# A change to a kernel

A Trainium2 kernel in raw Bass. Each change is traced through the code before it is run; then its result is given, and at the end why.

## The inputs

From the reference program:

~~~python
kernel_name = 'mk_seq_preln_d2_jaxref_r8_545c63'
~~~

The reference program's inputs, by name, type and shape:

~~~text
L0_attn_h_t: float32 [2, 1024, 128]
L0_attn_W_DQ: float32 [128, 32]
L0_attn_b_DQ: float32 [32]
L0_attn_W_UQ: float32 [32, 1024]
L0_attn_b_UQ: float32 [1024]
L0_attn_W_DKV: float32 [128, 32]
L0_attn_b_DKV: float32 [32]
L0_attn_W_UK: float32 [32, 1024]
L0_attn_b_UK: float32 [1024]
L0_attn_W_UV: float32 [32, 1024]
L0_attn_b_UV: float32 [1024]
L0_attn_W_QR: float32 [32, 256]
L0_attn_b_QR: float32 [256]
L0_attn_W_KR: float32 [128, 32]
L0_attn_b_KR: float32 [32]
L0_attn_W_O: float32 [1024, 128]
L0_attn_b_O: float32 [128]
L0_ffn_gate_w: float32 [8, 128]
L0_ffn_expert_gate: float32 [8, 352, 128]
L0_ffn_expert_up: float32 [8, 352, 128]
L0_ffn_expert_down: float32 [8, 128, 352]
L0_ffn_shared_gate: float32 [352, 128]
L0_ffn_shared_up: float32 [352, 128]
L0_ffn_shared_down: float32 [128, 352]
L1_attn_w_qkv: float32 [128, 384]
L1_attn_w_out: float32 [128, 128]
L1_ffn_Wr: float32 [128, 8]
L1_ffn_br: float32 [8]
L1_ffn_W1: float32 [8, 128, 128]
L1_ffn_b1: float32 [8, 128]
L1_ffn_W2: float32 [8, 128, 128]
L1_ffn_b2: float32 [8, 128]
~~~

## The kernel

This version passes the check below. Parts that the changes do not touch are left out, as marked.

~~~python
from contextlib import ExitStack
import numpy as np
import concourse.bass as bass
from concourse import mybir
ALU = mybir.AluOpType
ACT = mybir.ActivationFunctionType
AX_X = mybir.AxisListType.X
F32 = mybir.dt.float32
F32R = mybir.dt.float32r
BF16 = mybir.dt.bfloat16
I32 = mybir.dt.int32
P = 128
D = 128
B, S = 2, 1024
T = B * S
NT = T // P
TS = S // P
CH = 512
NCH = T // CH
TC = CH // P
EPS = 1e-5
H0, DK, DC, DR = 8, 128, 32, 32
NZ = 3 * DC + 2
NZM = NZ + 2
# ... lines 25 to 31 stand in the diff
FM = [128, 128, 96]
WCOLS = 2 * F0 + 3 * D
TOPK = 2
NB = TS * TOPK + E0 - 1
QUAD = 4
NQ = -(-NB // QUAD)
QUADS = [min(QUAD, NB - QUAD * g) for g in range(NQ)]
# ... lines 39 to 43 left out
HG = 4
U1 = B * (H1 // HG)
RS = 32
# ... lines 47 to 50 left out
for c in range(S // CH):
    j0 = c * TC
    ST1 += [(c, ((j, 0, CH),)) for j in range(j0 + 1)]
# ... lines 54 to 62 stand in the diff
        parts = [((i0, 0, P), (i0 + 2, P, 3 * P)), ((i0 + 1, 0, 2 * P),), ((i0 + 3, 0, CH),)]
# ... lines 64 to 80 left out
        self.sem, self.n = sem, 0
# ... lines 82 to 85 left out
def build(nc, d, out):
    with ExitStack() as ctx:
        def sb(name, shape, dt=F32):
            return ctx.enter_context(nc.sbuf_tensor(name, shape, dt))
        def sem(name):
# ... lines 91 to 101 stand in the diff
                  for n in ("to_experts", "of_experts"))
        xnT = sb("xnT", [P, T])
        stats = sb("stats", [P, NT, 6])
        mv = sb("mv", [P, NT, 2])
        lnv = sb("lnv", [P, 5, NT])
        ident = sb("ident", [P, P])
# ... lines 108 to 111 left out
        ones = sb("ones", [P, P])
# ... lines 113 to 117 left out
        e0, e1, e2 = H0 * 65, H0 * (65 + NZ), H0 * (65 + NZ + DC + 1)
        uk = early[:, 0:e0].rearrange("p (h n) -> p h n", h=H0)
        uq = early[:, e0:e1].rearrange("p (h n) -> p h n", h=H0)
        uv = early[:, e1:e2].rearrange("p (h n) -> p h n", h=H0)
# ... lines 122 to 139 stand in the diff
        key_stack1 = [stacks[:, i * HG * S:(i + 1) * HG * S].rearrange("p (r n) -> p r n", r=HG) for i in range(2)]
        query_stack1 = [cq[:, i * S:(i + 1) * S] for i in range(2)]
        cT = sb("cT", [P, 2, CH])
# ... lines 143 to 148 left out
        mx = [sb(f"mx{i}", [P, HG * TS]) for i in range(2)]
        mx_part = [sb(f"mx_part{i}", [P, HG * TS]) for i in range(2)]
        pt = sb("pt", [P, 8, CH])
        rden = sb("rden", [P, HG * TC])
        big = sb("big", [P, 2, TS, B, D])
# ... lines 154 to 175 left out
        qstage = [sb(f"qstage{i}", [P, TS, HG, RS], F32R) for i in range(2)]
# ... lines 177 to 182 stand in the diff
        norm = sb("norm", [P, 4, TC])
# ... lines 184 to 200 left out
        proj_in, zmap_in, vo_in = map(sem, ("proj_in", "zmap_in", "vo_in"))
        consts = sem("consts")
        identr_ok, ones_ok, fixed = sem("identr_ok"), sem("ones_ok"), sem("fixed")
        rows_fixed = sem("rows_fixed")
        ln_stats, ln_aggr, ln_var, ln_root, ln_step, ln_xn, ln_turn, ln_xT = map(
            sem, ("ln_stats", "ln_aggr", "ln_var", "ln_root", "ln_step", "ln_xn", "ln_turn", "ln_xT"))
# ... lines 207 to 219 stand in the diff
        x_load, y_store = ([sem(f"{n}{i}") for i in range(2)] for n in ("x_load", "y_store"))
        x_turn, xs_hi_ok, xs_lo_ok = map(sem, ("x_turn", "xs_hi_ok", "xs_lo_ok"))
        bg_mm, bu_mm, bsilu, bh_done, bh_turn, bh_T, by_mm, by_ok = map(
            sem, ("bg_mm", "bu_mm", "bsilu", "bh_done", "bh_turn", "bh_T", "by_mm", "by_ok"))
# ... lines 224 to 231 left out
        s1_mm, max1_done, m1_split, m1_turn, m1_rows = map(
            sem, ("s1_mm", "max1_done", "m1_split", "m1_turn", "m1_rows"))
        st1_mm, exp1_done, pv1_mm, ctx1_out = map(sem, ("st1_mm", "exp1_done", "pv1_mm", "ctx1_out"))
# ... lines 235 to 243 stand in the diff
        def _(sp):
# ... lines 245 to 266 left out
            for b in range(B):
                rows = xs[b].rearrange("(p r) n -> p (r n)", p=P)
# ... lines 269 to 271 left out
            def load(q):
# ... lines 273 to 277 left out
                rows = xs[b][g * QUAD * P:(g * QUAD + QUADS[g]) * P, :].rearrange("(k p) n -> p k n", p=P)
                sp.dma_start(blocks[:, q % 2, 0:QUADS[g], :], rows).then_inc(x_load[q % 2], 16)
            def store(q):
                b, g = q // NQ, q % NQ
                sp.wait_ge(by_ok, b * NB + g * QUAD + QUADS[g])
                rows = ys[b][g * QUAD * P:(g * QUAD + QUADS[g]) * P, :].rearrange("(k p) n -> p k n", p=P)
# ... lines 284 to 299 left out
        @block.gpsimd
# ... lines 301 to 307 stand in the diff
            nc.gpsimd.memset(mstage[:, :, :, 3 * DC:NZ].bitcast(F32), 1.0).then_inc(rows_fixed, 1)
# ... lines 309 to 358 stand in the diff
                                        ALU.subtract).then_inc(w_lo_ok, 1)
# ... lines 360 to 429 left out
        def _(act):
            def copy(dst, src):
                return nc.scalar.activation(dst, src, ACT.Copy)
# ... lines 433 to 462 left out
            def first_ckv(b):
                act.wait_ge(ckv_mm, b + 1)
                copy(ckv[:, :, b, 0:DC], ps[:, CKV_BANK, b * TS * DC:(b + 1) * TS * DC]
                     .rearrange("p (t n) -> p t n", n=DC)).then_inc(ckv_done, 1)
# ... lines 467 to 495 stand in the diff
                v = ps[:, PREP_BANKS[g], 0:4 * NZ].rearrange("p (h n) -> p h n", n=NZ)
                copy(zmap[0:DC, 4 * g:4 * g + 4, :], v[0:DC]).then_inc(prep_done, 1)
                copy(zmap[64:65, 4 * g:4 * g + 4, :], v[64:65]).then_inc(prep_done, 1)
# ... lines 499 to 520 left out
            first_ckv(1)
# ... lines 522 to 547 stand in the diff
            def gate_exps(b):
                act.wait_ge(gate_sub, b + 1)
                nc.scalar.activation(g8[:, 1, b * TS:(b + 1) * TS], g8[:, 0, b * TS:(b + 1) * TS], ACT.Exp).then_inc(gate_exp, 1)
            def shared_silu(c):
                for f in range(3):
                    n, m = 3 * c + f, FM[f]
                    act.wait_ge(eg_mm, n + 1)
# ... lines 555 to 573 stand in the diff
            shared_silu(0)
# ... lines 575 to 584 left out
            def front_qkv(c, t):
                i, b, bank = c % 2 * TC + t, c // 2, ps[:, FRONT_BANK, :]
# ... lines 587 to 624 left out
            def stack(u, pp, n):
                act.wait_ge(stack_turn, u * 4 + (n + 1))
                cols = slice(n // 2 * CH, (n // 2 + 1) * CH)
# ... lines 628 to 710 left out
        def _(pe):
            mm = nc.tensor.matmul
# ... lines 713 to 737 left out
            def first_z(k):
                h, c = k % HP, k // HP
# ... lines 740 to 844 stand in the diff
                ins = mm(ps[0:65, PREP_BANKS[g], r * NZ:(r + 1) * NZ], uk[:, h, :], uq[:, h, :], start=True, stop=True)
                if r == 3:
                    ins.then_inc(prep_mm, 1)
# ... lines 848 to 853 left out
            pe.wait_ge(prep_done, 4)
            pe.wait_ge(rows_fixed, N_ROWS_FIRST)
# ... lines 856 to 863 stand in the diff
                    first_z(2)
# ... lines 865 to 887 left out
                if n == 23:
                    make_z(1, 0, None)
                if n == 26:
# ... lines 891 to 939 stand in the diff
                    ins = nc.tensor.transpose(ps[:, XNT1_BANKS[c], t * P:(t + 1) * P], xn[:, c * TC + t, :], ident[:])
                ins.then_inc(ln_turn, 1)
# ... lines 942 to 978 left out
            pe.wait_ge(wm_in, 16)
# ... lines 980 to 986 stand in the diff
            pe.wait_ge(o_add, NCH)
# ... lines 988 to 1157 left out
                def piece(k, n):
                    if s and n < MX1_STEP[k]:
                        scores_max1(u + 1, 1 - pp, MX1_UPTO[k] - MX1_STEP[k] + n, False)
# ... lines 1161 to 1272 left out
        def _(dve):
# ... lines 1274 to 1304 left out
            def layer_norm(k, ready):
# ... lines 1306 to 1322 left out
                v.tensor_scalar(lnv[:, 3, :], lnv[:, 1, :], -0.5, 1.5, ALU.mult, ALU.add).then_inc(ln_step, 1)
                dve.wait_ge(ln_step, s + 4)
                v.tensor_tensor(lnv[:, 4, :], lnv[:, 2, :], lnv[:, 3, :], ALU.mult).then_inc(ln_step, 1)
# ... lines 1326 to 1332 stand in the diff
                cols, bank = slice(c * CH, (c + 1) * CH), CQ_BANKS[c]
                dve.wait_ge(cq_hi, c + 1)
                v.scalar_tensor_tensor(out=cq[DC:2 * DC, cols], in0=ps[DC:2 * DC, bank, :], scalar=bdq[DC:2 * DC, 0:1],
                                       in1=cq[DC:2 * DC, cols].bitcast(F32), op0=ALU.add,
                                       op1=ALU.subtract).then_inc(cq_lo, 1)
            def z_lo_part(u, pp, k):
                h, c = k % HP, k // HP
# ... lines 1340 to 1411 stand in the diff
            half_rstd(0, 0)
# ... lines 1413 to 1418 left out
            half_stats(0, 3)
# ... lines 1420 to 1427 stand in the diff
                    half_rstd(0, 1)
                if n == 8:
                    z_lo_part(0, 0, 2)
                if n == 10:
                    z_lo_part(0, 0, 3)
                if n == 15:
# ... lines 1434 to 1457 stand in the diff
                half_stats(1, c)
# ... lines 1459 to 1499 left out
            def slots(b):
                ts, o = slice(b * TS, (b + 1) * TS), 2 * P * b + TS * E0
                before = ps[:, ROUTE_BANK, o:o + TS * E0].rearrange("p (t e) -> p t e", e=E0)
                total = ps[:, ROUTE_BANK, o + TS * E0:o + TS * E0 + E0]
                used, start, end = (counts[:, j, :] for j in range(3))
# ... lines 1505 to 1805 left out
    uv, uvb = heads(a["L0_attn_W_UV"], a["L0_attn_b_UV"], DK)
# ... lines 1807 to 1856 left out
~~~

## The check

Each version is built for the chip and then run in the instruction-level simulator with its race detector on. The run must end, and the outputs must be finite and agree with the reference within bounds. A version can fail by a data race, a semaphore race, a deadlock, NaN or inf, wrong values, a read of memory that it has not written, or a refusal by the build. The simulator fills memory that was never written with NaN and refuses most reads of bytes that still belong to an earlier tile.

## Change 1, to the kernel above

~~~diff
--- before.py
+++ after.py
@@ -25,7 +25,9 @@
 HP = 2
 U0 = B * H0 // HP
 UH = H0 // HP
-K0 = (S // CH) * TS
+QH = S // CH
+HQ = HP * QH
+NPAIR = TS // 2
 SCALE0 = 1.0 / float(DK + DR) ** 0.5
 E0, F0 = 8, 352
 NE = E0 + 1
@@ -54,9 +56,27 @@
     ST1 += [(c, ((j0 + 1, 0, CH - P), (j0 + 3, CH - P, P))), (c, ((j0 + 2, 0, CH - 2 * P),))]
 K1 = len(ST1)
 K1_FIRST = [c for c, _ in ST1].index(1)
-MX0 = [(h, j, c) for c in range(S // CH) for j in range(TS) for h in range(HP)]
-MX0_STEP = 3
-Z0_SECOND, CTX0_BEFORE, CTX0_FIRST, TURN0_MAX, Z0_FIRST = (0, 1), 2, 10, (11, 11, 12, 13), (14, 15)
+MX0_FIRST = [(h, j, c) for c in range(QH) for j in range(TS) for h in range(HP)]
+MX0 = [(h, j, c) for c in range(QH) for h in range(HP) for j in range(TS)]
+NMX0 = len(MX0)
+def max_slots(u):
+    here = [(0, 4), (1, 2), (2, 5), (3, 5), (4, 4)] if u else [(0, 5), (1, 4), (2, 5), (3, 5), (4, 4)]
+    slots = [[] for _ in range(TS)]
+    n = NMX0 - sum(w for _, w in here)
+    for k, w in here:
+        for i in range(w):
+            slots[k].append((u + 1, n))
+            n += 1
+    assert n == NMX0
+    for k in range(5, TS):
+        slots[k] = [(u + 2, 4 * (k - 5) + i) for i in range(4)]
+    if u:
+        slots[1] = [None, None] + slots[1]
+    return [[p if p and p[0] < U0 else None for p in row] + [None] * (5 - len(row)) for row in slots]
+MAX0_AHEAD = 9
+Z0_AT = {0: (1, 2), 1: (1, 3), 3: (2, 0), 4: (2, 1)}
+TURN0_AT = {(5, 1): 0, (6, 0): 1, (6, 1): 2, (7, 0): 3}
+DEN0_AT = {3: 0, 5: 1, 7: 2}
 MX1 = []
 for i0, c in ((0, 0), (TC, 0), (TC, 1)):
     if c * TC == i0:
@@ -91,11 +111,11 @@
             return ctx.enter_context(nc.semaphore(name))
         ps = ctx.enter_context(nc.psum_tensor("ps", [P, 8, CH], F32))
         ps_wide, ps_pair, ps_ctx, ps_misc = ps[:, 0:4, :], ps[:, 4:6, :], ps[:, 6, :], ps[:, 7, :]
-        MAX0_BANKS, TURN0_BANKS, ST0_BANKS, CTX_BANK = (0, 1, 7), (2, 3), (4, 5), 6
+        MAX0_BANKS, TURN0_BANK, DEN_BANK, ST0_BANKS, CTX_BANK = (0, 1, 7), 2, 3, (4, 5), 6
         MAX1_BANKS, ST1_BANKS, TURN1_BANK = (0, 1), (2, 3, 4, 5), 7
         MAX0_BANKS_FIRST, MAX1_BANKS_FIRST = (4, 5, 7), MAX1_BANKS + ST1_BANKS
-        PREP_BANKS, VO_BANK, CKV_BANK = (0, 1), 7, 1
-        XNT_BANKS, CQ_BANKS, KV_BANKS, TURN0_BANKS_FIRST = (4, 5, 0, 0), (6, 0, 6, 6), (7, 1, 2, 3), (4, 5, 0, 1)
+        PREP_BANKS, VO_BANK, VO_BIAS_BANK, CKV_BANK, Z0_BANKS_FIRST = (0, 1), 6, 3, 1, (2, 3)
+        XNT_BANKS, CQ_BANKS, KV_BANKS, TURN0_BANKS_FIRST = (4, 5, 0, 0), (6, 0, 6, 6), (7, 1, 2, 3), (4, 5, 2, 3)
         x = sb("x", [P, NT, D])
         xn = sb("xn", [P, NT, D])
         xs, ys = ([nc.dram_tensor(f"{n}{b}", (NB * P, D), F32, kind="Internal").ap() for b in range(B)]
@@ -122,18 +142,16 @@
         wo = early[:, e2:].rearrange("p (h n) -> p h n", h=H0)
         v1 = early[:, 0:TS * B * H1 * (DH + 1)].rearrange("p (t b h w) -> p t b h w", t=TS, b=B, h=H1)
         zmap = sb("zmap", [65, H0, NZ])
-        zcur = sb("zcur", [65, HP, NZ])
         bo = sb("bo", [1, D])
-        vo = sb("vo", [P, 2, D])
-        vo_bias = sb("vo_bias", [1, D])
+        vo = sb("vo", [P, QH, 2, D])
+        vo_bias = sb("vo_bias", [P, D])
         a0, a1 = 4 * HP * S, 4 * HP * S + T
         rounded = sb("rounded", [P, a1 + HP * TS * NZM], F32R)
         cq = rounded[:, a0:a1]
         half = sb("half", [P, T])
         kvr = half[0:65, :]
         ao = half[:].rearrange("p (t b n) -> p t b n", t=TS, b=B)
-        ckv = sb("ckv", [P, TS, B, DC + 1])
-        ckv_cur = [sb(f"ckv_cur{i}", [P, TS, DC + 1]) for i in range(2)]
+        ckv = sb("ckv", [P, TS, B, DC])
         stacks = rounded[:, 0:a0]
         key_stack, query_stack = ([stacks[:, (2 * k + i) * HP * S:(2 * k + i + 1) * HP * S]
                                    .rearrange("p (h n) -> p h n", h=HP) for i in range(2)] for k in range(2))
@@ -177,6 +195,9 @@
         blocks = kstage[1][:].bitcast(F32).rearrange("p t h w -> p (t h w)").rearrange("p (q k n) -> p q k n", q=2, k=QUAD)
         spare = qstage[1][:].rearrange("p t h w -> p (t h w)")
         xs_hi, xs_lo = [x_hi, spare[:, 0:CH]], [x_lo[:], spare[:, CH:2 * CH]]
+        pair_sum = [[t.rearrange("p (i n) -> p i n", i=HQ)[:, i, :] for i in range(HQ)]
+                    for t in (xn[:].rearrange("p t n -> p (t n)"), xnT[:])]
+        ctxT = big[:].rearrange("p a t b n -> p (a t b n)").rearrange("p (b g c n) -> p b g c n", b=B, g=2, c=QH)
         rawqk = xn[:, TC:TC + 4, :].rearrange("p a n -> p (a n)").rearrange("p (k t n) -> p k t n", k=2, t=TS)
         zero = sb("zero", [P, 1])
         gelu_first = sb("gelu_first", [1, 1])
@@ -207,13 +228,13 @@
         prep_mm, prep_done = sem("prep_mm"), sem("prep_done")
         cq_mm, cq_hi, cq_lo, kv_mm, kv_done, ckv_mm, ckv_done = map(
             sem, ("cq_mm", "cq_hi", "cq_lo", "kv_mm", "kv_done", "ckv_mm", "ckv_done"))
-        zcur_ok, cq_copied, ckv_copied, ctx_T = map(sem, ("zcur_ok", "cq_copied", "ckv_copied", "ctx_T"))
-        ctx_turn, v_copied, ctx1_T, ctx1_turn = map(sem, ("ctx_turn", "v_copied", "ctx1_T", "ctx1_turn"))
+        cq_copied, ctx_T, pair_add, den_mm, bias_add = map(sem, ("cq_copied", "ctx_T", "pair_add", "den_mm", "bias_add"))
+        v_copied, ctx1_T, ctx1_turn = map(sem, ("v_copied", "ctx1_T", "ctx1_turn"))
         v_ones = sem("v_ones")
         z_mm, z_hi, z_lo, mx_ok, mx1_ok = map(sem, ("z_mm", "z_hi", "z_lo", "mx_ok", "mx1_ok"))
         s_mm, max_done, m_split, m_turn, m_rows = map(sem, ("s_mm", "max_done", "m_split", "m_turn", "m_rows"))
         st_mm, exp_done, pv_mm, ctx_out = map(sem, ("st_mm", "exp_done", "pv_mm", "ctx_out"))
-        o_turn, o_T, o_mm, o_add = map(sem, ("o_turn", "o_T", "o_mm", "o_add"))
+        o_mm, o_add = map(sem, ("o_mm", "o_add"))
         gate_mm, gate_step, gate_exp, gate_sub = map(sem, ("gate_mm", "gate_step", "gate_exp", "gate_sub"))
         chosen_in, count_mm, slot_ok, block_ok = map(sem, ("chosen_in", "count_mm", "slot_ok", "block_ok"))
         xs_zero, scattered = sem("xs_zero"), [sem(f"scattered{b}") for b in range(B)]
@@ -235,9 +256,21 @@
         o1_turn, o1_T, o1_mm, o1_add = map(sem, ("o1_turn", "o1_T", "o1_mm", "o1_add"))
         rt_mm, rt_step, idx_ok, chosen_ok, b2_ok = map(sem, ("rt_mm", "rt_step", "idx_ok", "chosen_ok", "b2_ok"))
         f_mm, gelu_done, y_mm, y_add = map(sem, ("f_mm", "gelu_done", "y_mm", "y_add"))
-        N_CONST = 4
+        N_CONST = 3
+        def z_bank(u, k):
+            return Z0_BANKS_FIRST[k % 2] if u == 0 or (u == 1 and k < 2) else TURN0_BANK
+        def max_bank(u, n):
+            return MAX0_BANKS_FIRST[n % 3] if u == 0 else MAX0_BANKS[((u - 1) * NMX0 + n) % 3]
+        def turn_bank(u, k):
+            return TURN0_BANKS_FIRST[k] if u == 0 else TURN0_BANK
+        def pt0(k, i):
+            return pt[:, HQ * (k % 2) + i, :]
+        def ctx_rows(pp, i):
+            h, c = i // QH, i % QH
+            g = HP * ((c + pp) % 2) + h
+            return slice(DC * g, DC * (g + 1))
         XT_BANK, FRONT_BANK, ROUTE_BANK, XNT1_BANKS = 7, 6, 6, (6, 7, 7, 4)
-        N_FIXED, N_ROWS_FIRST, N_ROWS = 2, 4, 6
+        N_FIXED, N_ROWS_FIRST, N_ROWS = 1, 4, 5
         PROJ_LOADS, ZMAP_LOADS, VO_LOADS, W0_LOADS, W1_LOADS = 5, 3, 3, 7, 8
         block = ctx.enter_context(nc.Block())
         @block.sync
@@ -301,7 +334,7 @@
         def _(pool):
             nc.gpsimd.memset(kvr[64:65, :], 1.0).then_inc(rows_fixed, 1)
             pool.wait_ge(rows_fixed, 1)
-            nc.gpsimd.memset(query_stack[0][96:NZ].bitcast(F32), 1.0).then_inc(rows_fixed, 1)
+            nc.gpsimd.memset(cq[96:NZ].bitcast(F32), 1.0).then_inc(rows_fixed, 1)
             pool.wait_ge(rows_fixed, 2)
             nc.gpsimd.memset(mstage[:, :, :, 0:3 * DC].bitcast(F32), 0.0).then_inc(rows_fixed, 1)
             pool.wait_ge(rows_fixed, 3)
@@ -309,50 +342,50 @@
             pool.wait_ge(rows_fixed, 4)
             nc.gpsimd.memset(key_stack[1][96:NZM].bitcast(F32), 1.0).then_inc(rows_fixed, 1)
             pool.wait_ge(rows_fixed, 5)
-            nc.gpsimd.memset(query_stack[1][96:NZ].bitcast(F32), 1.0).then_inc(rows_fixed, 1)
-            def first_copy_cq(pp, hf):
-                src = cq[0:3 * DC, hf * CH:(hf + 1) * CH]
-                nc.gpsimd.tensor_copy(query_stack[pp][0:3 * DC, :, hf * CH:(hf + 1) * CH],
+            def copy_cq(pp, b, hf):
+                cols = slice(hf * CH, (hf + 1) * CH)
+                src = cq[0:3 * DC, b * S + hf * CH:b * S + (hf + 1) * CH]
+                nc.gpsimd.tensor_copy(query_stack[pp][0:3 * DC, :, cols],
                                       src.unsqueeze(1).broadcast_to([3 * DC, HP, CH])).then_inc(cq_copied, 1)
             def second_norm_chunk(c):
                 for t in range(c * TC, (c + 1) * TC):
                     nc.gpsimd.tensor_scalar(xn[:, t, :], x[:, t, :], mv[:, t, 0:1], lnv[:, 4, t:t + 1],
                                             ALU.subtract, ALU.mult).then_inc(ln_xn, 1)
             pool.wait_ge(cq_lo, 1)
-            first_copy_cq(0, 0)
-            pool.wait_ge(prep_done, 4)
-            pool.wait_ge(zmap_in, 16 * ZMAP_LOADS)
-            for h in range(HP):
-                nc.gpsimd.tensor_copy(zcur[:, h, :], zmap[:, HP + h, :]).then_inc(zcur_ok, 1)
+            copy_cq(0, 0, 0)
             pool.wait_ge(cq_lo, 2)
-            first_copy_cq(0, 1)
+            copy_cq(0, 0, 1)
             pool.wait_ge(ln_step, 10)
             for c in range(2, NCH):
                 second_norm_chunk(c)
-            first_copy_cq(1, 0)
             nc.gpsimd.memset(zero[:], 0.0).then_inc(consts, 1)
-            nc.gpsimd.memset(ckv[:, :, :, DC:DC + 1], 1.0).then_inc(consts, 1)
             nc.gpsimd.memset(kstage[0][:].bitcast(F32), 0.0).then_inc(consts, 1)
             nc.gpsimd.memset(qstage[0][:].bitcast(F32), 0.0).then_inc(consts, 1)
-            def unit0(u, pp, wait):
-                if wait:
-                    pool.wait_ge(z_mm, u * 4)
-                    for h in range(HP):
-                        nc.gpsimd.tensor_copy(zcur[:, h, :], zmap[:, bass.ds((u % UH) * HP + h, 1), :]
-                                              .rearrange("p o n -> p (o n)")).then_inc(zcur_ok, 1)
-                    pool.wait_ge(pv_mm, u * K0 - K0)
-                nc.gpsimd.tensor_copy(ckv_cur[pp][:], ckv[:].rearrange("p t b n -> p t (b n)")
-                                      [:, :, bass.ds((u // UH) * (DC + 1), DC + 1)]).then_inc(ckv_copied, 1)
-            pool.wait_ge(ckv_done, 1)
-            pool.wait_ge(consts, N_CONST)
-            for u in range(2):
-                unit0(u, u, False)
-            pool.wait_ge(ckv_done, 2)
-            with pool.Fori(1, U0 // 2) as i:
-                for pp in range(2):
-                    unit0(i * 2 + pp, pp, True)
+            for hf in range(QH):
+                copy_cq(1, 0, hf)
+            def pair_adds(u, j):
+                G = u * NPAIR + j
+                for i in range(HQ):
+                    pool.wait_ge(exp_done, (u * TS + 2 * j + 1) * HQ + i + 1)
+                    if i == 0 and G >= 2:
+                        pool.wait_ge(den_mm, G - 1)
+                    nc.gpsimd.tensor_tensor(pair_sum[j % 2][i], pt0(0, i), pt0(1, i), ALU.add).then_inc(pair_add, 1)
+            pool.wait_ge(prep_done, 6)
+            pool.wait_ge(ln_xn, NT)
+            pool.wait_ge(ln_turn, NCH)
+            for u in range(U0):
+                for j in range(NPAIR):
+                    pair_adds(u, j)
+                    if u == 0:
+                        xc = x[:, j * TC:(j + 1) * TC, :]
+                        nc.gpsimd.tensor_tensor(xc, xc, vo_bias[:].unsqueeze(1).broadcast_to([P, TC, D]),
+                                                ALU.add).then_inc(bias_add, 1)
+                    if u in (UH - 1, UH) and j < QH:
+                        if j == 0:
+                            pool.wait_ge(st_mm, u * TS * HQ)
+                        copy_cq((u + 1) % 2, 1, j)
             pool.wait_ge(wm_in, 16)
-            pool.wait_ge(pv_mm, U0 * K0)
+            pool.wait_ge(pv_mm, U0 * TS)
             for e in range(E0):
                 pool.wait_ge(w_hi_ok, e + 1)
                 nc.gpsimd.tensor_tensor(w_lo[:, e, :], wm[:, e, 0:2 * F0], w_hi[:, e, :].bitcast(F32),
@@ -467,29 +500,30 @@
             def z_hi_copy(u, pp, k):
                 h, c = k % HP, k // HP
                 act.wait_ge(z_mm, u * 4 + (k + 1))
-                copy(key_stack[pp][0:NZ, h, c * CH:(c + 1) * CH], ps[0:NZ, TURN0_BANKS[k % 2], :]).then_inc(z_hi, 1)
-            def exps0(u, t, first):
-                for h in range(HP):
-                    act.wait_ge(st_mm, u * (HP * K0) + (HP * t + h + 1))
-                    if not (first and t < 4):
-                        act.wait_ge(pv_mm, u * K0 + (t - 3))
-                    nc.scalar.activation(pt[:, (HP * t + h) % 8, :], ps[:, ST0_BANKS[h], :], ACT.Exp,
-                                         scale=SCALE0).then_inc(exp_done, 1)
-            def context_T(u, c, first):
-                act.wait_ge(pv_mm, u * K0 + (c + 1) * TS)
-                if not first:
-                    act.wait_ge(ctx_turn, u * 2 + (c - 1))
-                copy(cT[:, c, :], ps[:, CTX_BANK, :]).then_inc(ctx_T, 1)
-            def unit0(u, pp, first=False, s=True, z=True):
-                for t in range(K0):
-                    exps0(u, t, first)
-                    if s and t in Z0_SECOND:
-                        z_hi_copy(u + 1, 1 - pp, 2 + Z0_SECOND.index(t))
-                    if t == TS:
-                        context_T(u, 0, first)
-                    if z and t in Z0_FIRST:
-                        z_hi_copy(u + 2, pp, Z0_FIRST.index(t))
-                context_T(u, 1, first)
+                copy(key_stack[pp][0:NZ, h, c * CH:(c + 1) * CH], ps[0:NZ, z_bank(u, k), :]).then_inc(z_hi, 1)
+            def exp0(u, pp, k, i):
+                G = u * TS + k
+                act.wait_ge(st_mm, G * HQ + i + 1)
+                if G >= 2 and i == 0:
+                    act.wait_ge(pv_mm, G - 1)
+                if G >= 2 and k % 2 == 0:
+                    act.wait_ge(pair_add, (G // 2 - 1) * HQ + i + 1)
+                nc.scalar.activation(pt0(k, i), ps[:, ST0_BANKS[i % 2], :], ACT.Exp, scale=SCALE0).then_inc(exp_done, 1)
+            def context_T(u):
+                act.wait_ge(pv_mm, (u + 1) * TS)
+                if u:
+                    act.wait_ge(ctx_out, 3 * u)
+                copy(cT[:, 1, :], ps[:, CTX_BANK, :]).then_inc(ctx_T, 1)
+            def unit0(u, pp):
+                for k in range(TS):
+                    for i in range(HQ):
+                        exp0(u, pp, k, i)
+                        if u and k == 0 and i == 1:
+                            context_T(u - 1)
+                    if k in Z0_AT:
+                        du, n = Z0_AT[k]
+                        if u + du < U0:
+                            z_hi_copy(u + du, (u + du) % 2, n)
             half_ln_act(0, 0)
             for g in range(2):
                 act.wait_ge(prep_mm, g + 1)
@@ -522,26 +556,18 @@
             act.wait_ge(rows_fixed, N_ROWS)
             for k in range(2):
                 z_hi_copy(1, 1, k)
-            unit0(0, 0, first=True)
-            unit0(1, 1)
-            with act.Fori(1, U0 // 2 - 1) as i:
-                unit0(i * 2, 0)
-                unit0(i * 2 + 1, 1)
-            unit0(U0 - 2, 0, z=False)
-            unit0(U0 - 1, 1, s=False, z=False)
+            act.wait_ge(prep_mm, 3)
+            copy(vo[:], ps[:, VO_BANK, :].rearrange("p (c g n) -> p c g n", c=QH, g=2)).then_inc(prep_done, 1)
             act.wait_ge(prep_mm, 4)
-            copy(vo[:], ps[:, VO_BANK, 0:2 * D].rearrange("p (g n) -> p g n", g=2)).then_inc(prep_done, 1)
-            copy(vo_bias[:], ps[0:1, VO_BANK, 2 * D:3 * D]).then_inc(prep_done, 1)
+            copy(vo_bias[:], ps[:, VO_BIAS_BANK, 0:D]).then_inc(prep_done, 1)
+            for u in range(U0):
+                unit0(u, u % 2)
+            context_T(U0 - 1)
             def hi_weights(e):
                 if e == 0:
                     act.wait_ge(wm_in, 16)
-                    act.wait_ge(pv_mm, U0 * K0)
+                    act.wait_ge(pv_mm, U0 * TS)
                 copy(w_hi[:, e, :], wm[:, e, 0:2 * F0]).then_inc(w_hi_ok, 1)
-            def output_T(c):
-                act.wait_ge(o_turn, 2 * c + 2)
-                if c >= 2:
-                    act.wait_ge(o_mm, c - 1)
-                copy(pt[:, 4 * (c % 2):4 * (c % 2) + 2, :], ps_wide[:, 2 * (c % 2):2 * (c % 2) + 2, :]).then_inc(o_T, 1)
             def second_xnT(c):
                 act.wait_ge(ln_turn, NCH + c + 1)
                 copy(xnT[:, c * CH:(c + 1) * CH], ps[:, XNT1_BANKS[c], :]).then_inc(ln_xT, 1)
@@ -555,19 +581,11 @@
                     if n >= 2:
                         act.wait_ge(h_done, n - 1)
                     nc.scalar.activation(pt[0:m, 6 + n % 2, :], ps[0:m, n % 2, :], ACT.Silu).then_inc(silu_done, 1)
-            output_T(0)
-            hi_weights(0)
-            hi_weights(1)
-            output_T(1)
-            hi_weights(2)
-            hi_weights(3)
-            output_T(2)
+            for e in range(3):
+                hi_weights(e)
             half_ln_act(1, 0)
-            hi_weights(4)
-            hi_weights(5)
-            output_T(3)
-            hi_weights(6)
-            hi_weights(7)
+            for e in range(3, E0):
+                hi_weights(e)
             second_xnT(0)
             second_xnT(1)
             gate_exps(0)
@@ -740,105 +758,102 @@
                 pe.wait_ge(kv_done, c + 1)
                 if k >= 2:
                     pe.wait_ge(z_lo, k - 1)
-                mm(ps[0:NZ, TURN0_BANKS[k % 2], :], zmap[:, h, :], kvr[:, c * CH:(c + 1) * CH],
+                mm(ps[0:NZ, z_bank(0, k), :], zmap[:, h, :], kvr[:, c * CH:(c + 1) * CH],
                    start=True, stop=True).then_inc(z_mm, 1)
             def value_maps():
+                for c in range(QH):
+                    for h in range(H0):
+                        g, r = h // 4, (h + 2 * c) % 4
+                        ins = mm(ps[DC * r:DC * (r + 1), VO_BANK, (2 * c + g) * D:(2 * c + g + 1) * D], uv[:, h, 0:DC], wo[:, h, :],
+                                 start=True, stop=True)
+                ins.then_inc(prep_mm, 1)
+            def value_bias():
+                o = ps[:, VO_BIAS_BANK, 0:D]
                 for h in range(H0):
-                    g, r = h // 4, h % 4
-                    ins = mm(ps[32 * r:32 * r + 32, VO_BANK, g * D:(g + 1) * D], uv[:, h, 0:DC], wo[:, h, :],
-                             start=True, stop=True)
-                ins.then_inc(prep_mm, 1)
-                for h in range(H0):
-                    mm(ps[0:1, VO_BANK, 2 * D:3 * D], uv[:, h, DC:DC + 1], wo[:, h, :], start=(h == 0), stop=False)
-                mm(ps[0:1, VO_BANK, 2 * D:3 * D], ones[0:1, 0:1], bo[:], start=False, stop=True).then_inc(prep_mm, 1)
+                    mm(o, uv[:, h, DC:DC + 1].broadcast_to([P, P]), wo[:, h, :], start=(h == 0), stop=False)
+                mm(o, ones[0:1, :], bo[:], start=False, stop=True).then_inc(prep_mm, 1)
             def make_z(u, k, before):
                 h, c = k % HP, k // HP
-                if k == 0:
-                    pe.wait_ge(zcur_ok, u * HP)
+                b, h0 = u // UH, u % UH * HP
                 if before:
-                    pe.wait_ge(*before)
-                mm(ps[0:NZ, TURN0_BANKS[k % 2], :], zcur[:, h, :], kvr[:, bass.ds((u // UH) * S + c * CH, CH)],
+                    pe.wait_ge(z_lo, before)
+                mm(ps[0:NZ, z_bank(u, k), :], zmap[:, h0 + h, :], kvr[:, b * S + c * CH:b * S + (c + 1) * CH],
                    start=True, stop=True).then_inc(z_mm, 1)
-            def scores_max(u, pp, s, first):
-                h, j, c = MX0[s]
-                if s == 0:
-                    pe.wait_ge(z_lo, u * 4 + 2)
-                    pe.wait_ge(cq_copied, u * 2 + 1)
-                if s == HP * TC:
-                    pe.wait_ge(cq_copied, u * 2 + 2)
-                if s == HP * TS:
-                    pe.wait_ge(z_lo, u * 4 + 4)
-                banks = MAX0_BANKS_FIRST if first else MAX0_BANKS
-                if s >= len(banks):
-                    pe.wait_ge(max_done, u * len(MX0) + (s + 1 - len(banks)))
-                elif not first:
-                    pe.wait_ge(max_done, u * len(MX0))
-                mm(ps[:, banks[s % len(banks)], :], query_stack[pp][0:NZ, h, j * P:(j + 1) * P],
-                   key_stack[pp][0:NZ, h, c * CH:(c + 1) * CH], start=True, stop=True).then_inc(s_mm, 1)
-            def turn_max(u, k, before, first=False):
+            def scores_max(u, n):
+                h, j, c = (MX0_FIRST if u == 0 else MX0)[n]
+                b, N = u // UH, u * NMX0 + n
+                pe.wait_ge(z_lo, 4 * u + (HP * c + h + 1 if u else HP * (c + 1)))
+                if c == 0 and (u == 0 and h == 0 or u == UH) and j % TC == 0:
+                    pe.wait_ge(cq_lo, QH * b + j // TC + 1)
+                if N >= 3:
+                    pe.wait_ge(max_done, N - 2)
+                mm(ps[:, max_bank(u, n), :], cq[0:NZ, b * S + j * P:b * S + (j + 1) * P],
+                   key_stack[u % 2][0:NZ, h, c * CH:(c + 1) * CH], start=True, stop=True).then_inc(s_mm, 1)
+            def turn_max(u, k):
                 h, hf = k // 2, k % 2
                 if k == 0:
                     pe.wait_ge(m_split, u * 2 + 2)
-                if before:
-                    pe.wait_ge(*before)
-                bank = TURN0_BANKS_FIRST[k] if first else TURN0_BANKS[hf]
+                    pe.wait_ge(z_lo, min(4 * (u + 1) + 2, 4 * U0))
+                elif u:
+                    pe.wait_ge(m_rows, u * 4 + k)
                 for t in range(TC):
-                    ins = nc.tensor.transpose(ps[0:NZM, bank, t * P:(t + 1) * P].bitcast(F32R),
+                    ins = nc.tensor.transpose(ps[0:NZM, turn_bank(u, k), t * P:(t + 1) * P].bitcast(F32R),
                                               mstage[:, h, hf * TC + t, :], identr[:])
                 ins.then_inc(m_turn, 1)
-            def scores(u, pp, h, t, first):
-                c, kt = t // TS, t % TS
-                if t == 0 and h == 0:
+            def scores(u, pp, k, i):
+                h, c = i // QH, i % QH
+                n = (u * TS + k) * HQ + i
+                if k == 0 and i == 0:
                     pe.wait_ge(m_rows, u * 4 + 4)
-                if not (first and t == 0):
-                    pe.wait_ge(exp_done, u * (HP * K0) + (HP * (t - 1) + h + 1))
-                mm(ps[:, ST0_BANKS[h], :], key_stack[pp][0:NZM, h, kt * P:(kt + 1) * P],
+                    pe.wait_ge(cq_copied, QH * (2 * (u // UH) + min(u % UH, 1) + 1))
+                if n >= 2:
+                    pe.wait_ge(exp_done, n - 1)
+                mm(ps[:, ST0_BANKS[i % 2], :], key_stack[pp][0:NZM, h, k * P:(k + 1) * P],
                    query_stack[pp][0:NZM, h, c * CH:(c + 1) * CH], start=True, stop=True).then_inc(st_mm, 1)
-            def values(u, pp, t, first):
-                c, kt = t // TS, t % TS
-                if t == 0:
-                    pe.wait_ge(ckv_copied, u + 1)
-                if kt == 0 and not (first and c == 0):
-                    pe.wait_ge(ctx_T, u * 2 + c)
-                pe.wait_ge(exp_done, u * (HP * K0) + (HP * t + HP))
-                for h in range(HP):
-                    ins = mm(ps[64 * h:64 * h + DC + 1, CTX_BANK, :], ckv_cur[pp][:, kt, :],
-                             pt[:, (HP * t + h) % 8, :], start=(kt == 0), stop=(kt == TS - 1))
+            def values(u, pp, k):
+                if k == 0 and u:
+                    pe.wait_ge(ctx_T, u)
+                pe.wait_ge(exp_done, (u * TS + k + 1) * HQ)
+                for i in range(HQ):
+                    ins = mm(ps[ctx_rows(pp, i), CTX_BANK, :], ckv[:, k, u // UH, :], pt0(k, i), start=(k == 0), stop=(k == TS - 1))
                 ins.then_inc(pv_mm, 1)
-            def turn_context(u, c, before):
-                pe.wait_ge(ctx_T, u * 2 + (c + 1))
-                if before:
-                    pe.wait_ge(*before)
-                for t in range(TC):
-                    ins = nc.tensor.transpose(ps[:, TURN0_BANKS[1 - c], t * P:(t + 1) * P],
-                                              cT[:, c, t * P:(t + 1) * P], ident[:])
-                ins.then_inc(ctx_turn, 1)
-            def unit0(u, pp, first=False, s=True, z=True):
-                def piece(t, n):
-                    if s and MX0_STEP * t + n < len(MX0):
-                        scores_max(u + 1, 1 - pp, MX0_STEP * t + n, False)
-                for t in range(K0):
-                    for h in range(HP):
-                        scores(u, pp, h, t, first)
-                        piece(t, h)
-                    if t:
-                        values(u, pp, t - 1, first)
-                    piece(t, 2)
-                    if s and t in Z0_SECOND:
-                        k = 2 + Z0_SECOND.index(t)
-                        make_z(u + 1, k, (z_lo, u * 4 + (k + 3)))
-                    if t == CTX0_BEFORE and not first:
-                        turn_context(u - 1, 1, (z_lo, u * 4 + 7) if s else None)
-                    if t == CTX0_FIRST:
-                        turn_context(u, 0, (z_lo, u * 4 + 8) if s else None)
-                    for k in range(4):
-                        if s and t == TURN0_MAX[k]:
-                            turn_max(u + 1, k, (m_rows, u * 4 + (k + 3)) if k >= 2 else (ctx_out, u * 4 + 2) if k
-                                     else None if first else (ctx_out, u * 4))
-                    if z and t in Z0_FIRST:
-                        k = Z0_FIRST.index(t)
-                        make_z(u + 2, k, (m_rows, u * 4 + (k + 7)))
-                values(u, pp, K0 - 1, first)
+            def denominators(u, pp, j):
+                if j == 0 and u:
+                    pe.wait_ge(ctx_out, 3 * (u - 1) + 1)
+                pe.wait_ge(pair_add, (u * NPAIR + j + 1) * HQ)
+                for i in range(HQ):
+                    ins = mm(ps[ctx_rows(pp, i), DEN_BANK, :], ones[:, 0:DC], pair_sum[j % 2][i], start=(j == 0), stop=(j == NPAIR - 1))
+                ins.then_inc(den_mm, 1)
+            def unit0(u, pp):
+                slots = max_slots(u)
+                def piece(k, n):
+                    if slots[k][n]:
+                        scores_max(*slots[k][n])
+                def turn(k, end):
+                    if u + 1 < U0 and (k, end) in TURN0_AT:
+                        turn_max(u + 1, TURN0_AT[k, end])
+                for k in range(TS):
+                    for i in range(2):
+                        scores(u, pp, k, i)
+                        piece(k, i)
+                    if k:
+                        values(u, pp, k - 1)
+                    elif u:
+                        values(u - 1, 1 - pp, TS - 1)
+                    if k == 1 and u:
+                        denominators(u - 1, 1 - pp, NPAIR - 1)
+                    if k in DEN0_AT:
+                        denominators(u, pp, DEN0_AT[k])
+                    turn(k, 0)
+                    for i in range(2, HQ):
+                        scores(u, pp, k, i)
+                        piece(k, i)
+                    piece(k, 4)
+                    if k in Z0_AT:
+                        du, n = Z0_AT[k]
+                        if u + du < U0:
+                            make_z(u + du, n, None if n == 2 else 4 * (u + du) + n)
+                    turn(k, 1)
             pe.wait_ge(zmap_in, 16 * ZMAP_LOADS)
             for h in range(H0):
                 g, r = h // 4, h % 4
@@ -856,8 +871,8 @@
             first_z(0)
             first_z(1)
             first_cq(1)
-            for n in range(len(MX0)):
-                scores_max(0, 0, n, True)
+            for n in range(NMX0):
+                scores_max(0, n)
                 if n == 2:
                     first_kv(1)
                 if n == 4:
@@ -891,49 +906,41 @@
                     make_z(1, 1, None)
             pe.wait_ge(identr_ok, 1)
             pe.wait_ge(ckv_done, B)
+            pe.wait_ge(cq_lo, NCH)
+            pe.wait_ge(consts, N_CONST)
+            for n in range(3):
+                scores_max(1, n)
+            pe.wait_ge(vo_in, 16 * VO_LOADS)
+            pe.wait_ge(ones_ok, 1)
+            pe.wait_ge(z_lo, 6)
+            value_maps()
+            value_bias()
+            for n in range(3, 6):
+                scores_max(1, n)
             for k in range(4):
-                turn_max(0, k, None, first=True)
-            pe.wait_ge(consts, N_CONST)
+                if k == 3:
+                    pe.wait_ge(prep_done, 6)
+                turn_max(0, k)
+            for n in range(6, MAX0_AHEAD):
+                scores_max(1, n)
             pe.wait_ge(rows_fixed, N_ROWS)
-            unit0(0, 0, first=True)
-            unit0(1, 1)
-            with pe.Fori(1, U0 // 2 - 1) as i:
-                unit0(i * 2, 0)
-                unit0(i * 2 + 1, 1)
-            unit0(U0 - 2, 0, z=False)
-            unit0(U0 - 1, 1, s=False, z=False)
-            pe.wait_ge(vo_in, 16 * VO_LOADS)
-            value_maps()
-            turn_context(U0 - 1, 1, (ctx_out, 4 * U0 - 2))
-            ctxn = big[:].rearrange("p a t b n -> p (a t b n)").rearrange("p (t b n) -> p t b n", t=TS, b=B)
-            def o_turns(c):
-                if c == 0:
-                    pe.wait_ge(ctx_out, 4 * U0)
-                if c >= 2:
-                    pe.wait_ge(o_T, c - 1)
-                for g in range(2):
-                    for t in range(TC):
-                        b, i = (c * TC + t) // TS, (c * TC + t) % TS
-                        ins = nc.tensor.transpose(ps_wide[:, 2 * (c % 2) + g, t * P:(t + 1) * P],
-                                                  ctxn[:, i, b, g * P:(g + 1) * P], ident[:])
-                    ins.then_inc(o_turn, 1)
+            for u in range(U0):
+                unit0(u, u % 2)
+            values(U0 - 1, 1, TS - 1)
             def o_mms(c):
-                pe.wait_ge(o_T, c + 1)
-                if c == 0:
-                    pe.wait_ge(prep_done, 6)
+                b, cc = c // QH, c % QH
+                pe.wait_ge(ctx_out, 3 * UH * (b + 1))
                 if c >= 2:
                     pe.wait_ge(o_add, c - 1)
                 for t in range(TC):
                     o = ps_pair[:, c % 2, t * P:(t + 1) * P]
                     for g in range(2):
-                        mm(o, pt[:, 4 * (c % 2) + g, t * P:(t + 1) * P], vo[:, g, :], start=(g == 0), stop=False)
-                    ins = mm(o, ones[0:1, :], vo_bias[:], start=False, stop=True)
+                        ins = mm(o, ctxT[:, b, g, cc, t * P:(t + 1) * P], vo[:, cc, g, :], start=(g == 0), stop=(g == 1))
                 ins.then_inc(o_mm, 1)
-            for c in range(NCH + 1):
-                if c < NCH:
-                    o_turns(c)
-                if c:
-                    o_mms(c - 1)
+            o_mms(0)
+            denominators(U0 - 1, 1, NPAIR - 1)
+            for c in range(1, NCH):
+                o_mms(c)
             def second_turns(c):
                 pe.wait_ge(ln_xn, NT + (c + 1) * TC)
                 for t in range(TC):
@@ -980,7 +987,6 @@
             second_turns(0)
             second_turns(1)
             gate_logits(0)
-            pe.wait_ge(o_T, NCH)
             shared_up(0)
             expert_counts(0)
             second_turns(2)
@@ -1326,7 +1332,6 @@
                 dve.wait_ge(ln_step, s + 5)
                 for c in LAST_NORM_ORDER[0:3] if k == 2 else range(NCH):
                     norm_chunk(c)
-            v.memset(ps[:, CTX_BANK, :], 0.0).then_inc(fixed, 1)
             v.memset(ones[:], 1.0).then_inc(ones_ok, 1)
             v.memset(key_stack[0][96:NZM].bitcast(F32), 1.0).then_inc(fixed, 1)
             def first_cq_lo(c):
@@ -1340,72 +1345,76 @@
                 cols = slice(c * CH, (c + 1) * CH)
                 dve.wait_ge(z_hi, u * 4 + (k + 1))
                 rows = slice(2 * DC, 3 * DC + 1)
-                v.tensor_tensor(key_stack[pp][rows, h, cols], ps[rows, TURN0_BANKS[k % 2], :],
+                v.tensor_tensor(key_stack[pp][rows, h, cols], ps[rows, z_bank(u, k), :],
                                 key_stack[pp][rows, h, cols].bitcast(F32), ALU.subtract).then_inc(z_lo, 1)
-            def copy_cq(u, pp, hf, wait):
-                if wait:
-                    dve.wait_ge(st_mm, u * (HP * K0) + (HP * TS * (hf + 1) - 2 * HP * K0))
-                src = cq[0:3 * DC, bass.ds((u // UH) * S + hf * CH, CH)]
-                v.tensor_copy(query_stack[pp][0:3 * DC, :, hf * CH:(hf + 1) * CH],
-                              src.unsqueeze(1).broadcast_to([3 * DC, HP, CH])).then_inc(cq_copied, 1)
-            def maximum(u, pp, s, first=False):
-                h, j, c = MX0[s]
-                banks = MAX0_BANKS_FIRST if first else MAX0_BANKS
-                dve.wait_ge(s_mm, u * len(MX0) + (s + 1))
-                v.tensor_reduce(mx_part[pp][:, s:s + 1], ps[:, banks[s % len(banks)], :], AX_X, ALU.max).then_inc(max_done, 1)
-            def split_max(u, pp, first):
-                dve.wait_ge(max_done, u * len(MX0) + len(MX0))
-                n = HP * TS
+            def maximum(u, n):
+                h, j, c = (MX0_FIRST if u == 0 else MX0)[n]
+                o = (c * HP + h) * TS + j
+                dve.wait_ge(s_mm, u * NMX0 + n + 1)
+                v.tensor_reduce(mx_part[u % 2][:, o:o + 1], ps[:, max_bank(u, n), :], AX_X, ALU.max).then_inc(max_done, 1)
+            def split_max(u):
+                pp, n = u % 2, HP * TS
+                dve.wait_ge(max_done, (u + 1) * NMX0)
                 v.tensor_tensor(mx[pp][:, 0:n], mx_part[pp][:, 0:n], mx_part[pp][:, n:2 * n],
                                 ALU.max).then_inc(mx_ok, 1)
                 dve.wait_ge(mx_ok, u + 1)
-                m = mx[pp][:, 0:n].rearrange("p (t h) -> p h t", h=HP)
-                if not first:
+                m = mx[pp][:, 0:n].rearrange("p (h t) -> p h t", h=HP)
+                if u:
                     dve.wait_ge(m_turn, u * 4)
                 v.tensor_scalar(mstage[:, :, :, NZ], m, -1.0, None, ALU.mult).then_inc(m_split, 1)
                 dve.wait_ge(m_split, u * 2 + 1)
                 v.scalar_tensor_tensor(out=mstage[:, :, :, NZ + 1], in0=m, scalar=-1.0,
                                        in1=mstage[:, :, :, NZ].bitcast(F32), op0=ALU.mult,
                                        op1=ALU.subtract).then_inc(m_split, 1)
-            def max_rows(u, pp, h, hf, first=False):
-                bank = TURN0_BANKS_FIRST[2 * h + hf] if first else TURN0_BANKS[hf]
-                dve.wait_ge(m_turn, u * 4 + (2 * h + hf + 1))
-                v.tensor_copy(query_stack[pp][96:NZM, h, hf * CH:(hf + 1) * CH],
-                              ps[96:NZM, bank, :]).then_inc(m_rows, 1)
-            ctxn = big[:].rearrange("p a t b n -> p (a t b n)").rearrange("p (t n) -> p t n", t=TS)
-            def contexts_out(u, c, first=False):
-                dve.wait_ge(ctx_turn, u * 2 + (c + 1))
-                a = ps[:, TURN0_BANKS[1 - c], :].rearrange("p (t h n) -> p t h n", t=TC, h=HP)
-                r = rden[:, 0:TC * HP].rearrange("p (t h) -> p t h", h=HP)
-                if not first:
-                    dve.wait_ge(ctx_out, u * 4 + 2 * c)
-                v.reciprocal(r, a[:, :, :, DC]).then_inc(ctx_out, 1)
-                dve.wait_ge(ctx_out, u * 4 + (2 * c + 1))
-                dst = ctxn[:, c * TC:(c + 1) * TC, bass.ds(u * (HP * DC), HP * DC)].rearrange("p t (h n) -> p t h n", h=HP)
-                v.tensor_tensor(dst, a[:, :, :, 0:DC], r.unsqueeze(3).broadcast_to([P, TC, HP, DC]),
-                                ALU.mult).then_inc(ctx_out, 1)
-            def unit0(u, pp, first=False, s=True, z=True):
-                for n in range(len(MX0)):
-                    if s and n == 1:
-                        copy_cq(u + 1, 1 - pp, 1, not first)
-                    for k in range(2):
-                        if s and n == MX0_STEP * (Z0_SECOND[k] + 1):
-                            z_lo_part(u + 1, 1 - pp, 2 + k)
-                    if n == MX0_STEP * (CTX0_BEFORE + 1) and not first:
-                        contexts_out(u - 1, 1)
-                    if s:
-                        maximum(u + 1, 1 - pp, n)
-                if s:
-                    split_max(u + 1, 1 - pp, False)
-                contexts_out(u, 0, first)
-                if s:
-                    for h in range(HP):
-                        for hf in range(2):
-                            max_rows(u + 1, 1 - pp, h, hf)
-                if z:
-                    copy_cq(u + 2, pp, 0, True)
-                    for k in range(2):
-                        z_lo_part(u + 2, pp, k)
+            def max_rows(u, k):
+                if u >= U0:
+                    return
+                h, hf = k // 2, k % 2
+                dve.wait_ge(m_turn, u * 4 + k + 1)
+                v.tensor_copy(query_stack[u % 2][96:NZM, h, hf * CH:(hf + 1) * CH],
+                              ps[96:NZM, turn_bank(u, k), :]).then_inc(m_rows, 1)
+            def contexts_out(u):
+                pp, b, g = u % 2, u // UH, u % UH // 2
+                dve.wait_ge(den_mm, (u + 1) * NPAIR)
+                v.reciprocal(cT[:, 0, :], ps[:, DEN_BANK, :]).then_inc(ctx_out, 1)
+                dve.wait_ge(ctx_out, 3 * u + 1)
+                dve.wait_ge(ctx_T, u + 1)
+                for c in range(QH):
+                    r0 = 2 * DC * ((c + pp) % 2)
+                    rows = slice(r0, r0 + 2 * DC)
+                    v.tensor_tensor(ctxT[rows, b, g, c, :], cT[rows, 1, :], cT[rows, 0, :], ALU.mult).then_inc(ctx_out, 1)
+            def unit0(u):
+                slots = max_slots(u)
+                def pieces(k, *ns):
+                    for n in ns:
+                        if slots[k][n]:
+                            maximum(*slots[k][n])
+                def z_lo_at(k):
+                    du, n = Z0_AT[k]
+                    if u + du < U0:
+                        z_lo_part(u + du, (u + du) % 2, n)
+                pieces(0, 0, 1, 2, 3, 4)
+                z_lo_at(0)
+                pieces(1, 0, 1, 2, 3, 4)
+                if u:
+                    contexts_out(u - 1)
+                z_lo_at(1)
+                pieces(2, 0, 1, 2, 3, 4)
+                pieces(3, 0, 1, 2, 3, 4)
+                z_lo_at(3)
+                pieces(4, 0, 1, 2, 3, 4)
+                if u + 1 < U0:
+                    split_max(u + 1)
+                z_lo_at(4)
+                pieces(5, 0, 1, 2, 3, 4)
+                max_rows(u + 1, 0)
+                pieces(6, 0, 1)
+                max_rows(u + 1, 1)
+                pieces(6, 2, 3, 4)
+                max_rows(u + 1, 2)
+                pieces(7, 0, 1)
+                max_rows(u + 1, 3)
+                pieces(7, 2, 3, 4)
             for c in range(2):
                 half_stats(0, c)
             half_var(0, 0)
@@ -1420,8 +1429,8 @@
             half_var(0, 1)
             z_lo_part(0, 0, 0)
             z_lo_part(0, 0, 1)
-            for n in range(len(MX0)):
-                maximum(0, 0, n, True)
+            for n in range(NMX0):
+                maximum(0, n)
                 if n == 1:
                     first_cq_lo(1)
                 if n == 3:
@@ -1434,24 +1443,24 @@
                     first_cq_lo(2)
                 if n == 19:
                     first_cq_lo(3)
-            split_max(0, 0, True)
-            for h in range(HP):
-                for hf in range(2):
-                    max_rows(0, 0, h, hf, first=True)
-            dve.wait_ge(cq_lo, NCH)
-            dve.wait_ge(cq_copied, 3)
-            for k in range(2):
-                z_lo_part(1, 1, k)
-            unit0(0, 0, first=True)
-            unit0(1, 1)
-            with dve.Fori(1, U0 // 2 - 1) as i:
-                unit0(i * 2, 0)
-                unit0(i * 2 + 1, 1)
-            unit0(U0 - 2, 0, z=False)
-            unit0(U0 - 1, 1, s=False, z=False)
-            contexts_out(U0 - 1, 1)
+                if n == 27:
+                    z_lo_part(1, 1, 0)
+                if n == 30:
+                    z_lo_part(1, 1, 1)
+            split_max(0)
+            for n in range(6):
+                maximum(1, n)
+            for k in range(4):
+                max_rows(0, k)
+            for n in range(6, MAX0_AHEAD):
+                maximum(1, n)
+            for u in range(U0):
+                unit0(u)
+            contexts_out(U0 - 1)
             def add_output1(c):
                 dve.wait_ge(o_mm, c + 1)
+                if c == 0:
+                    dve.wait_ge(bias_add, NCH)
                 xc = x[:, c * TC:(c + 1) * TC, :].rearrange("p t n -> p (t n)")
                 v.tensor_tensor(xc, ps_pair[:, c % 2, :], xc, ALU.add).then_inc(o_add, 1)
                 dve.wait_ge(o_add, c + 1)
~~~

### Trace

1. Hunks in order.
- Constants: K0 goes. QH=2, HQ=4, NPAIR=4, NMX0=32, `max_slots` and the `Z0_AT`, `TURN0_AT`, `DEN0_AT` schedules come.
- Banks: turn 2, denominators 3, VO 6, VO bias 3, first turns (4,5,2,3).
- Buffers: zcur and ckv_cur go, ckv loses its ones column, vo becomes [P,2,2,D], vo_bias [P,D]. pair_sum aliases xn and xnT; ctxT aliases big.
- Semaphores: pair_add, den_mm, bias_add added; N_CONST 3, N_FIXED 1, N_ROWS 5.
- Pool: copies cq, adds exp pairs, adds the bias into x.
- ACT, PE, DVE: units unrolled, four exps per key tile, contexts kept transposed; output turns removed.

2. Initial counts. rows_fixed increments are kvr, cq, mstage zeros, mstage ones, key_stack[1]: 5 = N_ROWS, the first four covering N_ROWS_FIRST. consts has zero, kstage and qstage: 3. The CTX memset carried one `fixed` increment, leaving one. prep_done is 2 per group (4), then vo (5), vo_bias (6). prep_mm is 2, then 3 and 4.
 Space: 196+528+16 floats leave and 256 come, so it shrinks.

3. Does the max schedule cover each score once? At u=0 the widths sum to 23, so n starts at 9 = MAX0_AHEAD and ends at 31; k=5..7 takes unit 2, n=0..11. At u=1 the widths sum to 20, n starts at 12 and ends at 31. The middle units repeat this, and u=7 gives only None. PE and DVE visit the same list in order, so s_mm and max_done are linear. `max_done, N - 2` frees the bank three back. Across the unit 0/1 change, N=34 writes bank 7, last used by n=29, and waits 32. N=32 and 33 take banks 0 and 1, covered by `cq_lo, NCH` and `ckv_done, B`.
 The column `(c*HP+h)*TS+j` agrees with the split's halves and "(h t)".

4. scores_max now reads `cq[0:NZ]`. Rows 96:98 come from `memset(cq[96:NZ]...)`, before PE's rows_fixed 4. Rows 0:96 are the ones copied before under cq_lo; unit 0 waits 1 then 2, and PE waits 4 before unit 1. The ACT lines of cq_hi are left out.
 Query rows 96:100 are wholly written by max_rows from mstage, so the removed query memsets are not missed.

5. Z tiles. Count order is unit 0: 4, unit 1: 2, then two for unit u+1 and two for u+2 in each unit. Is key_stack[pp] overwritten while unit u reads it? z(u+2,0) covers columns 0:512, key tiles 0..3; it is issued at the end of k=3, after all four scores, and ACT waits its z_mm. The Trainium skill states that matmuls complete in program order, so those reads are over. Columns 512: are replaced in unit u+1, when unit u's scores are finished.
 Bank 2: n=2 has no wait, but scores(u,0,0) waited `m_rows, u*4+4`; n=3, 0 and 1 wait the previous z_lo. turn_max k=0 waits 4(u+1)+2, which covers z(u+2,1) in the preceding unit's call; unit 7 waits 32, the total. It closes.

6. First turns and value maps. z(1,0) and z(1,1) sit in banks 2 and 3; PE waits z_lo 6 before value_bias in bank 3. turn_max(0,3) in bank 3 waits prep_done 6. Bank 6 was last a cq bank, read by cq_lo 4. DVE reaches z_lo 6 after n=30; PE's make_z calls are at n=23 and 26, so no cycle. ACT copies vo after those z_hi copies.
 Single-matmul maps with start share bank 6: `first_mm` clears bits, not data, by the skill's PSUM page, and nothing accumulates there. Rows r=(h+2c)%4 fill all quadrants. The bias stationary is a step-0 free-dimension read of uv, M=128, fp32; partitions still come from dim 0. The vo_in loads' issue lines are left out.

7. exp and pt. exp(G,i) overwrites pt read by values(G-2): `pv_mm, G-1` covers it. Pool's reads: at even k, `pair_add, (G//2-1)*HQ+i+1`; at odd k the preceding even tile has already waited all four. ST banks: matmul n waits exp_done n-1, so n-2 has been read.
 Pool waits exp 2j+1, and `den_mm, G-1` before rewriting the buffer of pair G-2.

8. Is there a cycle? exp k=4 needs pair 1, which needs no denominator in unit 0. exp k=6 needs pair 2, needing den 0 at PE k=3. Next unit's k=0 needs pair 3, needing den 1 at k=5; its k=2 needs pair 0, needing den 2 at k=7; its k=4 needs den 3, issued at k=1. Each precedes.
 ACT stops at context_T(u-1) after exp i=1; PE issues values(u-1,7) after scores i=1, whose exps are already done. values(u,0) at k=1 waits that ctx_T.
 DVE: contexts_out(u-1) follows pieces(1); PE issues den 3 before its piece slots 2 and 3. DVE's reciprocal precedes den 0 at k=3. Turns at (5,1),(6,0),(6,1),(7,0) match max_rows after 5, (6,0..1), (6,2..4), (7,0..1).

9. Aliased xn and xnT. Pool waits ln_xn 16 and ln_turn 4 before writing xn. xnT's projection reads precede exp_done through PE order. Later LN writes to xn follow add_output1, after contexts_out(7), which waits den_mm 32. xnT is rewritten after second turns. Closed.

10. Contexts. values writes M=32 at 0/32/64/96, four quadrants in bank 6, separate zero regions; the denominators do likewise in bank 3. So the removed bank memset leaves no unwritten partition. ctx_T protects bank 6; ctx_out 3(u-1)+1 protects bank 3; ACT waits `ctx_out, 3*u` before rewriting cT.
 Mapping: quadrant 2((c+pp)%2)+h; the vo row for head 2pp+h is (2pp+h+2c)%4, the same. ctxT has 2·2·2·512=4096 floats = big.

11. Pool copies: cq_copied reaches 2, 4, 6, 8; units 0, 1, 4, 5 wait exactly these. At u=3 st_mm 96 covers unit 2's query_stack[0]; u=4 waits 128 for unit 3. Batch 1's cq is ordered through exp_done, since PE waited cq_lo 4.
 Whether any left-out early buffer overlaps query_stack[1]'s second half does not show.

12. Tail. o_mms(0) in bank 4 follows values waiting all exps, and waits ctx_out 12; c=2 waits 24 = 3·8. den 3 of unit 7 is issued before o_mms(2), so DVE can reach 24. add_output1 waits bias_add 4, and Pool's x rewrite follows all norms. Banks 0 and 1 for shared_up are free after m_split of unit 7; bank 6 after ctx_T(7). hi_weights keeps the pv_mm total, 64.

13. No fault follows from the printed lines. The riskiest new access is Pool reading pt while ACT recycles it; `act.wait_ge(pair_add, (G // 2 - 1) * HQ + i + 1)` closes it. The remaining doubt is in left-out aliases and load waits. The forecast is a pass.

Verdict before the run: it passes the check (chance of passing: 82 in 100).

### Result

The version failed with a data race.

~~~text
RaceCondition: Single-core race (core 0)
WRITE(cT) without proper synchronization with prior op READ(cT) which is DVE instruction #422, but this WRITE is only synchronized with DVE instructions through #421.
Prior Instruction I-11942 : DVE TensorTensor wait:S[ctx_T]>=7 out=[dt.float32@big_set+3072:[[4096, 64], [1, 512]]] in=[dt.float32@cT_set+512:[[1024, 64], [1, 512]], dt.float32@cT_set:[[1024, 64], [1, 512]]] op=AluOpType.mult  update:S[ctx_out]++1
Current Instruction I-11945 : DVE Reciprocal wait:S[den_mm]>=32 out=[dt.float32@cT_set:[[1024, 128], [1, 512]]] in=[dt.float32@ps_set+1536:[[4096, 128], [1, 512]]]  update:S[ctx_out]++1
~~~

## Trying a fix

The message has DVE's reciprocal of unit 7 (`den_mm` 32) writing `cT[:, 0, :]` while instruction #422, unit 6's first multiply (`ctx_T` 7, `ctxT` offset 3072), may still read it. Within DVE, too, a write after a read needs a wait or an explicit drain. For earlier units the last `denominators` follows `values(u + 1, 1 - pp, 0)`, which waits `ctx_T` u+1, and ACT raised that after `ctx_out, 3 * u`. Unit 7 has no successor: `denominators(U0 - 1, 1, NPAIR - 1)` follows no `ctx_T` 8, and its bank wait was only `ctx_out` 3*6+1 = 19, the reciprocal #421. DVE waits `ctx_T` 8 only after writing. A repair can make the reciprocal wait for all 3u earlier increments. A wait in `contexts_out` states this directly and serves every unit. The printed `mx`, `mx_part` and `pair_sum` rewrites have their waits.

~~~diff
--- before.py
+++ after.py
@@ -1377,4 +1377,6 @@
                 pp, b, g = u % 2, u // UH, u % UH // 2
                 dve.wait_ge(den_mm, (u + 1) * NPAIR)
+                if u:
+                    dve.wait_ge(ctx_out, 3 * u)
                 v.reciprocal(cT[:, 0, :], ps[:, DEN_BANK, :]).then_inc(ctx_out, 1)
                 dve.wait_ge(ctx_out, 3 * u + 1)
~~~

Each unit makes three `ctx_out` increments, so for unit 7 the new wait is 21 and covers both multiplies of unit 6. All of them stand earlier in DVE's own stream, so no cycle arises. No count or space changes. The remaining risk is a second fault in the tail, where `xn`, `xnT`, `pt` and `cT` are reused by lines partly left out. Chance of passing: 86 in 100.

The patched version passed the check.

The patched version passed, which confirms that the race is gone and that none hidden behind it shows in the simulator; it was not run on a chip. The patch cures the fault and takes back no part of the change. It adds an order only at unit 7's reciprocal, since the path through `ctx_T` already ordered those of the earlier units. Moving `dve.wait_ge(ctx_T, u + 1)` above the reciprocal should also serve, by way of ACT's `ctx_out, 3 * u`, but no run tested that.

## Why change 1 failed

The rule that decides the case comes from the message: DVE program order alone does not order this write after the read. Before the change, `dve.wait_ge(ctx_out, u * 4 + 2 * c)` stood before the old reciprocal and protected its scratch. On a chip the outcome is unclear: the Trainium skill gives VectorE a strict FIFO queue and measures stale same-engine reads after writes, but this is a write after a read.

The trace in hindsight. Step 10 went wrong. Its "ACT waits `ctx_out, 3*u` before rewriting cT" covers only ACT's write of `cT[:, 1, :]`. DVE's own rewrite of `cT[:, 0, :]` was never tested, and its order was taken for granted.

Step 12 came close: it placed the last `denominators` before `o_mms(2)` for deadlock, without asking which DVE increments `den_mm` 32 carries. Tracing the last trip would have answered that. The removed wait before the old reciprocal was a printed warning. Step 13's "No fault follows from the printed lines" is therefore false, and its chosen riskiest access, Pool reading `pt`, was not the one that failed. The recounted totals in steps 2, 3 and 11 hold.

To carry over. When a rewrite drops a same-engine wait before a scratch buffer is reused, trace which increments the remaining wait carries, above all in the last trip, where a detour through the next unit's work no longer exists.
